# Two transformer layers with experts, token routing and windowed attention

A Trainium2 kernel in Tile, and a series of changes to it. Each change is traced through the code, then its result is given.

The first layer normalises 2048 tokens, accumulates linear-attention products over the tokens in four PSUM tiles, and then runs per-block heads, shared units and sixteen weighted experts. The second layer picks 256 tokens by a threshold search over counts in `routing`, runs them through a small attention and MLP block, and applies windowed attention to every token. The windowed part loops over query blocks `Q` and head groups `g`: PE fills score tiles from `ps_s`, ACT takes their exponential into `pt` or `acc_pool`, and PE sums values into `av` while V, G and PE collect the denominators. Each unit's `values` and `gathered` are emitted one unit late, and the generator `ending` spreads the division and the output projection over the following units. Tracked dependencies and the slots of each tag order the engines.

## The inputs

The reference program's inputs, by name, type and shape:

~~~text
L0_attn_hidden_states: float32 [1, 2048, 512]
L0_attn_q_w: float32 [512, 512]
L0_attn_q_b: float32 [512]
L0_attn_k_w: float32 [512, 512]
L0_attn_k_b: float32 [512]
L0_attn_v_w: float32 [512, 512]
L0_attn_v_b: float32 [512]
L0_attn_o_w: float32 [512, 512]
L0_attn_o_b: float32 [512]
L0_ffn_sw1: float32 [256, 512]
L0_ffn_swg: float32 [256, 512]
L0_ffn_sw2: float32 [512, 256]
L0_ffn_rw1: float32 [16, 256, 128]
L0_ffn_rwg: float32 [16, 256, 128]
L0_ffn_rw2: float32 [16, 128, 256]
L0_ffn_Wg: float32 [16, 512]
L0_ffn_Wdown: float32 [128, 512]
L0_ffn_Wup: float32 [512, 128]
L0_ffn_biases: float32 [16]
L1_attn_w_qkv: float32 [512, 1536]
L1_attn_w_out: float32 [512, 512]
L1_attn_q_gamma: float32 [32]
L1_attn_k_gamma: float32 [32]
L1_ffn_w_router: float32 [512]
L1_ffn_wq: float32 [512, 2048]
L1_ffn_bq: float32 [2048]
L1_ffn_wk: float32 [512, 1024]
L1_ffn_bk: float32 [1024]
L1_ffn_wv: float32 [512, 1024]
L1_ffn_bv: float32 [1024]
L1_ffn_wo: float32 [2048, 512]
L1_ffn_w_gate: float32 [512, 2048]
L1_ffn_w_up: float32 [512, 2048]
L1_ffn_w_down: float32 [2048, 512]
L1_ffn_ln1_w: float32 [512]
L1_ffn_ln2_w: float32 [512]
~~~

## The kernel

This version passes the check below. Parts that the changes do not touch are left out, as marked.

~~~python
import math
from contextlib import ExitStack
from itertools import chain
import numpy as np
import concourse.bass as bass
import concourse.tile as tile
from concourse import mybir
from concourse._compat import with_exitstack
from concourse.masks import make_block_diagonal, make_identity
F32 = mybir.dt.float32
BF16 = mybir.dt.bfloat16
AF = mybir.ActivationFunctionType
ALU = mybir.AluOpType
AX = mybir.AxisListType
PSUM = bass.MemoryType.PSUM
P = 128
T = 2048
NT = T // P
D = 512
NC = D // P
HEADS, HD = 16, 32
TB = 512
NTB = T // TB
E, TOPK, LAT, HID = 16, 8, 128, 256
WIN = 1024
NWB = WIN // P + 1
K2 = T // 8
NH2, NKV2, HD2 = 16, 8, 128
INTER = 2048
NEG = -1e30
LOW = -3e38
@with_exitstack
def two_layer_kernel(ctx: ExitStack, tc: tile.TileContext, a: dict, out: bass.AP):
    nc = tc.nc
    V, S, G, PE = nc.vector, nc.scalar, nc.gpsimd, nc.tensor
    cpool = ctx.enter_context(tc.tile_pool(name="consts", bufs=1))
    keep = ctx.enter_context(tc.tile_pool(name="keep", bufs=1))
    def const(shape, name, pool=cpool, dtype=F32):
        return pool.tile(shape, dtype, tag=name, name=name)
# ... lines 40 to 54 left out
    res_d = tc.dram_tile([T, D], F32, name="res_d")
    def load(eng, dst, src):
        eng.dma_start(out=dst, in_=src)
    def layernorm_stats(pool, dst, src, name):
        st = pool.tile([P, 6], F32, tag="bnst", name=name)
        V.bn_stats(out=st, in_=src)
        V.bn_aggr(out=dst, in_=st)
    def rsqrt_into(dst, var, eps, scale=1.0):
        S.activation(dst, var, AF.Sqrt, bias=eps, scale=scale)
        V.reciprocal(dst, dst)
    def normed(first, xr, pool):
        n = len(xr)
        mean = mv2[:, first : first + n, 0]
        rs = pool.tile([P, 4], F32, tag="rs2", name=f"rs2_{first}")
        sb = pool.tile([P, 2, 4], F32, tag="sb2", name=f"sb2_{first}")
# ... lines 70 to 72 left out
        for i, xt in enumerate(xr):
            t = first + i
            rows = slice(t * P, (t + 1) * P)
            xn = pool.tile([P, D], F32, tag="xn2", name=f"xn2_{t}")
            V.tensor_scalar(xn, xt, mv2[:, t, 0:1], rs[:, i : i + 1], ALU.subtract, ALU.mult)
            load(nc.sync, xn_d[rows, :], xn)
            sj = pool.tile([P, D], F32, tag="sj", name=f"sj_{t}", bufs=1)
# ... lines 80 to 86 left out
    def transpose4(pool, src_of, dst, name, copy, tag="tr"):
        tp = pool.tile([P, NC, P], F32, tag=tag, name=name)
        for c in range(NC):
            PE.transpose(tp[:, c, :], src_of(c), ident)
        copy(dst, tp)
    def vcopy(o, i):
        V.tensor_copy(o, i)
    def scopy(o, i):
        S.copy(o, i)
    wq_in = ExitStack()
    wq_pool = wq_in.enter_context(tc.tile_pool(name="wqp", bufs=1, side="right"))
# ... lines 98 to 100 left out
    with ExitStack() as l0:
        xp = xp_in.enter_context(tc.tile_pool(name="xp", bufs=1, side="right"))
        w0 = l0.enter_context(tc.tile_pool(name="w0", bufs=1))
        def weight(name, shape, src, pool=w0):
            t = const(shape, name, pool)
            load(nc.sync, t, src)
            return t
# ... lines 108 to 113 left out
        with ExitStack() as p1:
            w1 = p1.enter_context(tc.tile_pool(name="w1", bufs=1))
            wk1 = p1.enter_context(tc.tile_pool(name="wk1", bufs=2))
            ps_kv = p1.enter_context(tc.tile_pool(name="ps_kv", bufs=1, space=PSUM))
            ps1 = p1.enter_context(tc.tile_pool(name="ps1", bufs=2, space=PSUM))
            kc = "(c p) o -> p c o"
            x = {}
            def load_x(t):
                x[t] = wk1.tile([P, D], F32, tag="x", name=f"x_{t}", bufs=8)
                load(nc.sync, x[t], a["x"][t * P : (t + 1) * P, :])
# ... lines 124 to 154 left out
            def stats(lo, hi):
                for t in range(lo, hi):
                    layernorm_stats(wk1, mv[:, t, :], x[t], f"st_{t}")
                rsqrt_into(rstd[:, lo:hi], mv[:, lo:hi, 1], eps5)
            stats(0, 1)
            stats(1, 4)
            def gates(b):
                parts = ps1.tile([P, TB], F32, tag="mm", name=f"pgp_{b}")
# ... lines 163 to 167 left out
                gp = wk1.tile([P, TB], F32, tag="gp", name=f"gp_{b}", bufs=1)
                scopy(gp, parts)
                pg = ps1.tile([P, 4, E], F32, tag="tr", name=f"pg_{b}")
# ... lines 171 to 175 left out
            def ranked(b):
# ... lines 177 to 179 left out
                sc = wk1.tile([P, 4, E], F32, tag="sc", name=f"sc_{b}", bufs=1)
                V.tensor_tensor(sc, pr, rb.unsqueeze(1).to_broadcast([P, 4, E]), ALU.add)
                for i in range(4):
                    other = sc[:, i, :].unsqueeze(1).to_broadcast([P, E, E])
                    own = sc[:, i, :].unsqueeze(2).to_broadcast([P, E, E])
                    gt = wk1.tile([P, E, E], F32, tag="gt", name=f"gt_{b}_{i}")
                    eq = wk1.tile([P, E, E], F32, tag="eq", name=f"eq_{b}_{i}")
# ... lines 187 to 191 left out
            gx = [ps_kv.tile([P, D], F32, tag=f"gx{g}", name=f"gx{g}") for g in range(NC)]
            def gathered(t, kk, xn):
                for g in range(NC):
                    PE.matmul(
                        gx[g], kk[:, g * P : (g + 1) * P], xn, start=t == 0, stop=t == NT - 1
                    )
            before = None
            for t in range(NT):
# ... lines 200 to 225 left out
                xn = wk1.tile([P, D], F32, tag="xn", name=f"xn_{t}", bufs=3)
# ... lines 227 to 234 left out
                pk = ps1.tile([P, D], F32, tag="mm", name=f"pk_{t}")
                for c in range(NC):
                    PE.matmul(pk, xt[:, c, :], k_wT[:, c, :], start=c == 0, stop=c == NC - 1)
                kk = wk1.tile([P, D], F32, tag="kk", name=f"kk_{t}")
                V.tensor_tensor(kk, pk, kb, ALU.add)
                ke = wk1.tile([P, D], F32, tag="ke", name=f"ke_{t}")
# ... lines 241 to 252 left out
            for g in range(NC):
                gs.append(wk1.tile([P, D], F32, tag="gs", name=f"gs_{g}", bufs=4))
                (vcopy if g % 2 else scopy)(gs[g], gx[g])
            gates(NTB - 1)
            def turned_g(g):
                gT = wk1.tile([P, NC, P], F32, tag="ke", name=f"gT_{g}")
                transpose4(
                    ps1, lambda c: gs[g][:, c * P : (c + 1) * P], gT, f"trg_{g}",
                    scopy,
                )
                return gT
            gT = turned_g(0)
            for g in range(NC):
                cols = slice(g * P, (g + 1) * P)
                this, gT = gT, turned_g(g + 1) if g < NC - 1 else None
                kv = ps1.tile([P, P + 1], F32, tag="mm", name=f"kv_{g}")
# ... lines 269 to 273 left out
                ks = wk1.tile([P, 1], F32, tag="ks", name=f"ks_{g}")
# ... lines 275 to 279 left out
        with ExitStack() as p3:
            wk = p3.enter_context(tc.tile_pool(name="wk3", bufs=2, reuse_waits="tile"))
            ps_acc = p3.enter_context(
                tc.tile_pool(name="ps_acc", bufs=1, space=PSUM, reuse_waits="tile")
            )
            ps = p3.enter_context(tc.tile_pool(name="ps3", bufs=7, space=PSUM, reuse_waits="tile"))
            def mm(name):
                return ps.tile([P, TB], F32, tag="mm", name=name)
            def glu(pa, pg, dst, name):
                r = wk.tile([P, TB], F32, tag="r", name=f"r_{name}")
                S.activation(r, pg, AF.Relu)
                S.activation(r, r, AF.Square)
                V.tensor_tensor(dst, pa, r, ALU.mult)
            class Head:
                def __init__(self, b):
                    self.b = b
                    self.atT = wk.tile([P, NC, TB], F32, tag="atT", name=f"atT_{b}")
                    self.sh = wk.tile([P, 2, TB], F32, tag="sh", name=f"sh_{b}")
                def projected(self, g):
# ... lines 299 to 305 left out
                    qe = wk.tile([P, TB], F32, tag="qe", name=f"qe_{b}_{g}")
                    V.tensor_scalar(qe, pq, q_b[:, g : g + 1], 0.0, ALU.add, ALU.min)
                    qr = wk.tile([P, TB], F32, tag="qr", name=f"qr_{b}_{g}")
# ... lines 309 to 312 left out
                def divided(self, g, qe, qr):
                    b = self.b
                    pz = mm(f"pz_{b}_{g}")
                    PE.matmul(pz, bdz[:, g, :], qe, start=True, stop=True)
                    V.tensor_scalar_add(qr, pz, 1e-6)
                    V.reciprocal(qr, qr)
                    V.tensor_tensor(self.atT[:, g, :], qe, qr, ALU.mult)
                def latent(self):
                    b = self.b
                    pl = mm(f"pl_{b}")
                    for c in range(NC):
                        PE.matmul(
                            pl, WdT[:, c, :], xnT[b][:, c, :], start=c == 0, stop=c == NC - 1
                        )
                    self.xl = wk.tile([P, TB], F32, tag="xl", name=f"xl_{b}")
                    scopy(self.xl, pl)
                def shared(self, j):
                    b = self.b
                    hb = slice(j * P, (j + 1) * P)
                    pa, pg = mm(f"sa_{b}_{j}"), mm(f"sg_{b}_{j}")
                    for wT, pp in ((swgT, pg), (sw1T, pa)):
                        for c in range(NC):
                            PE.matmul(
                                pp, wT[:, c, hb], xnT[b][:, c, :],
                                start=c == 0, stop=c == NC - 1,
                            )
                    glu(pa, pg, self.sh[:, j, :], f"s{b}_{j}")
                def steps(self):
                    last = self.projected(0)
                    yield
# ... lines 343 to 354 left out
            def expert_weights():
# ... lines 356 to 361 left out
                for q in range(NTB):
# ... lines 363 to 367 left out
                    ws = wk.tile([E, TB], F32, tag="xw", name=f"ws_{q}", bufs=3)
                    scopy(ws, wp)
                    load(nc.sync, w_d[:, q * TB : (q + 1) * TB], ws)
            def folded():
                for g in range(NC):
                    pb = mm(f"pb_{g}")
                    PE.transpose(pb[:, 0:P], bd[:, g, :], ident)
                    scopy(bd[:, g, :], pb[:, 0:P])
                for g in range(NC):
                    pw = mm(f"pw_{g}")
                    PE.matmul(pw, bd[:, g, :], o_wT[:, g, :], start=True, stop=True)
                    scopy(o_wT[:, g, :], pw)
# ... lines 380 to 388 left out
            for b in range(NTB):
# ... lines 390 to 393 left out
                acc = ps_acc.tile([P, TB], F32, tag="acc", name=f"acc_{b}")
                late = []
                def gathered(behind):
                    while len(late) > behind:
                        e, j, h = late.pop(0)
                        PE.matmul(
                            acc, rw2T[:, j, e, :], h,
                            start=e == 0 and j == 0, stop=e == E - 1 and j == 1,
                        )
                for e in range(E):
                    xw = wk.tile([P, TB], F32, tag="xw", name=f"xw_{b}_{e}", bufs=3)
# ... lines 405 to 408 left out
                    for j in range(2):
# ... lines 410 to 414 left out
                        h = wk.tile([P, TB], F32, tag="h", name=f"h_{b}_{e}_{j}", bufs=4)
# ... lines 416 to 421 left out
                accT = wk.tile([P, TB], F32, tag="accT", name=f"accT_{b}", bufs=1)
                scopy(accT, acc)
                if b == NTB - 1:
                    xp_in.close()
                    def pool(name, bufs):
                        return p4.enter_context(
                            tc.tile_pool(name=name, bufs=bufs, side="right", reuse_waits="tile")
                        )
                    w4, xq, xt4 = pool("w4", 1), pool("xq", 3), pool("xt4", 3)
                    xnq = {}
                    def load_xn(t):
                        xnq[t] = xq.tile([P, D], F32, tag="xn", name=f"xnq_{t}")
                        load(nc.sync, xnq[t], xn_d[t * P : (t + 1) * P, :])
                    def turned(t, pool, tag):
                        xn = xnq.pop(t)
                        if t + 2 < NT:
                            load_xn(t + 2)
                        xnt = xt4.tile([P, NC, P], F32, tag="xnt", name=f"xnt_{t}")
                        transpose4(
                            pool, lambda c: xn[:, c * P : (c + 1) * P], xnt, f"tr2_{t}", scopy, tag
                        )
                        return xnt
# ... lines 444 to 451 left out
                for i in range(TB // P):
                    t = b * (TB // P) + i
                    xr.append(wk.tile([P, D], F32, tag="xr", name=f"xr_{t}", bufs=4))
                    load(nc.sync, xr[i], res_d[t * P : (t + 1) * P, :])
                for i in range(TB // P):
                    t = b * (TB // P) + i
                    tok = slice(i * P, (i + 1) * P)
                    if t == NT - 1:
                        xnt = turned(0, ps, "mm")
                    po = mm(f"po_{b}_{i}")
                    for g in range(NC):
                        PE.matmul(po, atT[:, g, tok], o_wT[:, g, :], start=g == 0, stop=False)
                    for j in range(2):
                        PE.matmul(po, sh[:, j, tok], sw2T[:, j, :], start=False, stop=False)
                    PE.matmul(po, accT[:, tok], WuT, start=False, stop=True)
                    V.tensor_tensor(xr[i], po, xr[i], ALU.add)
                    layernorm_stats(wk, mv2[:, t, :], xr[i], f"st2_{t}")
                    if b == NTB - 1:
# ... lines 470 to 472 left out
    l1 = ctx.enter_context(tc.tile_pool(name="l1", bufs=1, reuse_waits="tile"))
    ident_b = const([P, P], "ident_b", l1, BF16)
    G.tensor_copy(ident_b, ident)
    mask = const([P, 3, P], "mask", l1)
    maskT = const([P, 2, P], "maskT", l1)
    maskT_b = const([P, 2, P], "maskT_b", l1, BF16)
    mask_b = const([P, 3, P], "mask_b", l1, BF16)
    for m in (mask, maskT):
        G.memset(m, 0.0)
    for m, step, mult in (
        (mask[:, 0, :], 1, -1), (mask[:, 2, :], -1, 1), (maskT[:, 0, :], -1, 1), (maskT[:, 1, :], 1, -1)
    ):
        G.affine_select(
            out=m, in_=m, pattern=[[step, P]], compare_op=ALU.is_ge, fill=NEG, base=0,
            channel_multiplier=mult,
        )
    G.tensor_copy(mask_b, mask)
    G.tensor_copy(maskT_b, maskT)
    ones_b = const([P, P], "ones_b", l1, BF16)
    G.memset(ones_b, 1.0)
    ones_f = const([P, HD], "ones_f", l1)
    G.memset(ones_f, 1.0)
    idx = const([P, 2], "idx", l1, mybir.dt.int32)
    zero = const([P, 1], "zero", l1)
    listed = const([P, 2, 2], "listed", l1)
    xs = const([P, 2, D], "xs", l1)
    rope2 = const([P, 2, P], "rope2", l1)
    row_d = tc.dram_tile([P, NT], F32, name="row_d")
    v_d = tc.dram_tile([T, D], F32, name="v_d")
    list_d = [tc.dram_tile([K2 + T, 2], F32, name=f"list_d{n}") for n in range(4)]
    qkv = ctx.enter_context(tc.tile_pool(name="qkv", bufs=1, reuse_waits="tile"))
    qT = const([P, NC, T], "qT", qkv)
    kT = const([P, NC, T], "kT", qkv)
    negT = const([P, NC, T], "negT", qkv, BF16)
    parts, mxs, nms = [], [], []
    for n in range(2):
        pn = const([P, NC, 4, HD], f"parts{n}", l1, BF16)
        G.memset(pn, 0.0)
        parts.append(pn)
        mxs.append(const([P, NC, 4, 3], f"mx{n}", l1))
        nms.append(const([P, NC, 4, 2], f"nm{n}", l1))
    def maxima(i, ps_a):
        nb = min(i + 1, NWB)
        kb0 = i + 1 - nb
        nch = -(-nb // 4)
        mx, nm, pn = mxs[i % 2], nms[i % 2], parts[i % 2]
        for g in range(NC):
            lo = 0
            for c in range(nch):
# ... lines 522 to 525 left out
                pS = ps_a.tile([P, 4, 4 * P], F32, tag="a", name=f"pa_{i}_{g}_{c}")
# ... lines 527 to 548 left out
        def turn(pool, tag):
            tn = pool.tile([P, NC, P], BF16, tag=tag, name=f"tn_{i}")
            for g in range(NC):
                PE.transpose(tn[:, g, :], pn[:, g].rearrange("p h d -> p (h d)"), ident_b)
            scopy(negT[:, :, i * P : (i + 1) * P], tn)
        yield turn
    class Steps:
        def __init__(self, ps_a):
            self.ps_a, self.pool, self.tag, self.rate = ps_a, None, None, 0.0
            self.steps, self.now, self.owed, self.done, self.turn = iter(()), -1, 0.0, 0, None
        def place(self, pool, tag, rate):
            self.pool, self.tag, self.rate = pool, tag, rate
        def some(self, below=NT, weight=1.0):
            self.owed += self.rate * weight
            while self.owed >= 1.0 - 1e-6:
                if not self.one(below):
                    self.owed = 0.0
                else:
                    self.owed -= 1.0
# ... lines 568 to 583 left out
        def turned(self):
            if self.turn is not None:
                self.turn(self.pool, self.tag)
                self.turn = None
        def rest(self):
            while self.one():
                pass
    def rows_of(j):
        return bass.IndirectOffsetOnAxis(ap=idx[:, j : j + 1], axis=0)
    def gather(dst, src, j):
        G.indirect_dma_start(out=dst, out_offset=None, in_=src[:, :], in_offset=rows_of(j))
    tight = dict(space=PSUM, reuse_waits="tile")
    NSTEPS = sum(NC * -(-min(i + 1, NWB) // 4) for i in range(NT))
    pa_in = ExitStack()
    ps_a = pa_in.enter_context(tc.tile_pool(name="ps_a", bufs=1, **tight))
    early = Steps(ps_a)
    with p4:
        wka, r5, wk = pool("wka", 2), pool("r5", 1), pool("wk4", 2)
        ps = p4.enter_context(tc.tile_pool(name="ps4", bufs=3, **tight))
        ps_t = p4.enter_context(tc.tile_pool(name="ps_t4", bufs=1, **tight))
# ... lines 604 to 606 left out
        HH = HD // 2
# ... lines 608 to 620 left out
        def normed_qk(t, pp):
            qk = wk.tile([P, 2, HEADS, HD], F32, tag="qk", name=f"qk_{t}")
            t1 = wka.tile([P, 2, HEADS, HD], F32, tag="t1", name=f"t1_{t}")
            rr = wka.tile([P, 2, HEADS], F32, tag="rr", name=f"rr_{t}")
# ... lines 625 to 628 left out
            for j in range(2):
                V.tensor_tensor(
                    qk[:, j], pp[j].rearrange("p (h d) -> p h d", d=HD),
                    rr[:, j].unsqueeze(2).to_broadcast([P, HEADS, HD]), ALU.mult,
                )
            rope = V if t == NT - 1 else G
            rope.tensor_tensor(
                t1, qk, cosg[:, t].unsqueeze(2).to_broadcast([P, 2, HEADS, HD]), ALU.mult
            )
            t2 = wka.tile([P, 2, HEADS, HD], F32, tag="t2", name=f"t2_{t}")
            for lo, s0 in ((0, HH), (HH, 0)):
                rope.tensor_tensor(
                    t2[:, :, :, lo : lo + HH], qk[:, :, :, s0 : s0 + HH],
                    sing[:, t, :, lo : lo + HH].unsqueeze(2).to_broadcast([P, 2, HEADS, HH]),
                    ALU.mult,
                )
            rope.tensor_tensor(qk, t1, t2, ALU.add)
            return qk
        def turned_qk(t, qk, j):
            dst = (qT, kT)[j]
            transpose4(
                ps_t, lambda g: qk[:, j, 4 * g : 4 * g + 4, :].rearrange("p h d -> p (h d)"),
                dst[:, :, t * P : (t + 1) * P], f"trqk_{t}_{j}", scopy,
            )
        def routing():
            after = const([P, P], "after", r5)
            G.memset(after, 1.0)
            G.affine_select(
                out=after, in_=after, pattern=[[1, P]], compare_op=ALU.is_gt, fill=0.0,
                base=0, channel_multiplier=-1,
            )
            ones = const([P, P], "ones", r5)
            G.memset(ones, 1.0)
            tokc = const([P, NT, 2], "tokc", r5)
            G.iota(tokc[:, :, 0], pattern=[[P, NT]], base=0, channel_multiplier=1,
                   allow_small_or_imprecise_dtypes=True)
            G.tensor_copy(tokc[:, :, 1], score)
            empty = const([P, 2, 2], "empty", r5)
# ... lines 667 to 670 left out
            def small(name, n=NT, dtype=F32):
                return const([P, n], name, r5, dtype)
            STEPS = (512, 4, 1)
            steps = const([P, 3], "steps", r5)
            for k, step in enumerate(STEPS):
                G.iota(steps[:, k : k + 1], pattern=[[0, 1]], base=step, channel_multiplier=step,
                       allow_small_or_imprecise_dtypes=True)
# ... lines 678 to 692 left out
            def read(src, name):
                dst = wk.tile(src.shape, F32, tag="read", name=name)
                scopy(dst, src)
                return dst
            def largest(m, first, name):
                load(nc.sync, row_d, m)
                row = r5.tile([P, NT * P], F32, tag="row", name=f"row_{name}")
                load(nc.sync, row, row_d.rearrange("p t -> (p t)").partition_broadcast(P))
                base = small(f"base_{name}", 1)
                G.memset(base, float(first))
                for _ in range(4):
                    yield
                for k, step in enumerate(STEPS):
                    thr = wk.tile([P, 1], F32, tag="thr", name=f"thr_{name}{k}")
                    S.activation(thr, steps[:, k : k + 1], AF.Identity, bias=base)
                    ge = r5.tile([P, NT * P], BF16, tag="ge", name=f"ge_{name}{k}")
                    cnt = wk.tile([P, 1], F32, tag="cnt", name=f"cnt_{name}{k}")
                    V.tensor_scalar(ge, row, thr, None, ALU.is_ge, ALU.add, accum_out=cnt)
                    V.tensor_scalar(cnt, cnt, K2 - 0.5, None, ALU.is_ge)
                    yield
                    yield
                    pc = ps_t.tile([P, 1], F32, tag="tr", name=f"pc_{name}{k}")
                    PE.matmul(pc, ones, cnt, start=True, stop=True)
                    S.activation(base, pc, AF.Identity, bias=base, scale=float(step))
                    yield
                return base
            th = yield from largest(hi, -32768, "h")
            low, above = small("low"), small("above")
            G.tensor_scalar(low, hi, th, None, ALU.is_equal)
            G.tensor_tensor(low, low, lo, ALU.mult)
            G.tensor_scalar(above, hi, th, 1e6, ALU.is_gt, ALU.mult)
            G.tensor_tensor(low, above, low, ALU.add)
            tl = yield from largest(low, 1, "l")
            same, inc, turn = small("same"), small("inc"), small("turn")
            G.tensor_scalar(above, low, tl, None, ALU.is_gt)
            G.tensor_scalar(same, low, tl, None, ALU.is_equal)
            def in_front(which, more, name):
# ... lines 730 to 739 left out
                pl = ps_t.tile([P, NT], F32, tag="tr", name=name)
# ... lines 741 to 765 left out
            for n in range(4):
                place = wka.tile([P, 2 * HEADS], mybir.dt.int32, tag="rr", name=f"place_{n}")
# ... lines 768 to 778 left out
            lists = xt4.tile([P, 4, 2, 2], F32, tag="xnt", name="lists")
# ... lines 780 to 786 left out
            tok = xt4.tile([P, 2], F32, tag="xnt", name="tok")
# ... lines 788 to 794 left out
            nil = xt4.tile([P, 1], F32, tag="xnt", name="nil")
# ... lines 796 to 801 left out
        for t in range(NT):
            pp = []
            for j in range(3):
                pj = ps.tile([P, D], F32, tag="pj", name=f"p{j}_{t}")
# ... lines 806 to 824 left out
            vt = wk.tile([P, D], F32, tag="vt", name=f"vt_{t}")
# ... lines 826 to 835 left out
    with ExitStack() as p5:
        f5 = p5.enter_context(tc.tile_pool(name="f5", bufs=1, side="right", reuse_waits="tile"))
        fw = p5.enter_context(tc.tile_pool(name="fw", bufs=5, side="right", reuse_waits="tile"))
        wk = p5.enter_context(tc.tile_pool(name="wk6", bufs=2, side="right", reuse_waits="tile"))
        ps = p5.enter_context(tc.tile_pool(name="ps6", bufs=4, **tight))
        late = early
        late.place(ps, "mm", (NSTEPS - late.done) / 182.0)
        def stream(src, name):
            t = fw.tile([P, NC, D], F32, tag="fw", name=name)
            load(nc.sync, t, src.rearrange("(c p) o -> p c o", p=P))
            return t
# ... lines 847 to 852 left out
        def rms_norm_T(src, which, name):
            hT = wk.tile([P, NC, K2], F32, tag="hT", name=f"hT_{name}", bufs=1)
            for j in range(2):
                ss = wk.tile([P, 1], F32, tag="ss", name=f"ss_{name}_{j}")
                h = wk.tile([P, D], F32, tag="qv", name=f"hn_{name}_{j}", bufs=1)
# ... lines 858 to 860 left out
                tp = ps.tile([P, NC, P], F32, tag="mm", name=f"trh_{name}_{j}")
# ... lines 862 to 868 left out
        def project(hT, wt, j, bias, dst, name):
            pj = ps.tile([P, D], F32, tag="mm", name=name)
            for c in range(NC):
                PE.matmul(
                    pj, hT[:, c, j * P : (j + 1) * P], wt[:, c, :], start=c == 0, stop=c == NC - 1
                )
                if c % 2:
                    late.some(weight=1.7)
            V.tensor_tensor(dst, pj, bias, ALU.add)
        hT = rms_norm_T(xs, 0, "a")
        NHC = D // HD2
        HH2 = HD2 // 2
        def rope_project(w_in, b_in, ch, dst, name):
            cs = slice(ch * D, (ch + 1) * D)
            wt = stream(w_in[:, cs], f"{name}w_{ch}")
            bt = wk.tile([P, D], F32, tag="bt", name=f"{name}b_{ch}")
            load(nc.sync, bt, b_in[cs].partition_broadcast(P))
            for j in range(2):
                qv = wk.tile([P, NHC, HD2], F32, tag="qv", name=f"{name}v_{ch}_{j}", bufs=1)
# ... lines 888 to 890 left out
                r1 = wk.tile([P, NHC, HD2], F32, tag="r1", name=f"{name}r1_{ch}_{j}", bufs=2)
                r2 = wk.tile([P, NHC, HD2], F32, tag="r2", name=f"{name}r2_{ch}_{j}", bufs=1)
# ... lines 893 to 905 left out
        def turn():
            if turning:
                turning.pop(0)()
        def rope_projected(*args):
            for later in rope_project(*args):
                turn()
                turning.append(later)
        for ch in range(NKV2 // NHC):
            rope_projected(a["wk"], a["bk"], ch, k2T[:, ch * NHC : (ch + 1) * NHC, :], "k2")
        def values():
            for ch in range(NKV2 * HD2 // D):
                cs = slice(ch * D, (ch + 1) * D)
                wt = stream(a["wv"][:, cs], f"v2w_{ch}")
                bt = wk.tile([P, D], F32, tag="bt", name=f"v2b_{ch}")
                load(nc.sync, bt, a["bv"][cs].partition_broadcast(P))
                for j in range(2):
                    project(hT, wt, j, bt, v2[:, j, cs], f"v2p_{ch}_{j}")
                    turn()
        oT = f5.tile([P, NH2, K2], F32, tag="big", name="oT")
        def queries(ch):
            q2T = wk.tile([P, NHC, K2], F32, tag="q2T", name=f"q2T_{ch}")
            rope_projected(a["wq"], a["bq"], ch, q2T, "q2")
            return q2T
        def attend(ch, q2T):
            rep = NH2 // NKV2
            probs = []
            for j in range(2):
                n = (j + 1) * P
                nm = f"{ch}_{j}"
                pr = wk.tile([P, NHC, K2], F32, tag="pr", name=f"pr_{nm}")
                mx = wk.tile([P, 2, NHC], F32, tag="mx2", name=f"mx2_{nm}")
                for h0 in range(0, NHC, 2):
                    pS = ps.tile([P, 2, K2], F32, tag="mm", name=f"s2_{nm}_{h0}")
# ... lines 939 to 963 left out
            for j in range(2):
                nm = f"{ch}_{j}"
                pT = []
                for b in range(j + 1):
                    pT.append(wk.tile([P, NHC, P], F32, tag="pT", name=f"pT_{nm}_{b}"))
# ... lines 969 to 973 left out
                po = ps.tile([P, NHC, P], F32, tag="mm", name=f"o2_{nm}")
# ... lines 975 to 986 left out
        def attended(ch):
            wt = stream(a["wo"][ch * D : (ch + 1) * D, :], f"wo_{ch}")
            for i in range(NC):
                h = ch * NC + i
                for j in range(2):
                    PE.matmul(
                        pa[j], oT[:, h, j * P : (j + 1) * P], wt[:, i, :],
                        start=h == 0, stop=h == NH2 - 1,
                    )
                late.some(weight=1.7)
# ... lines 997 to 1006 left out
        pa = [ps.tile([P, D], F32, tag="mm", name=f"pao_{j}") for j in range(2)]
# ... lines 1008 to 1015 left out
        NFC = INTER // D
        act = f5.tile([P, INTER // P, K2], F32, tag="big", name="act")
        for ch in range(NFC):
# ... lines 1019 to 1021 left out
            for i in range(NC):
                fs = slice(i * P, (i + 1) * P)
                pg = ps.tile([P, K2], F32, tag="mm", name=f"mg_{ch}_{i}")
# ... lines 1025 to 1027 left out
                pu = ps.tile([P, K2], F32, tag="mm", name=f"mu_{ch}_{i}")
# ... lines 1029 to 1031 left out
                sg = wk.tile([P, K2], F32, tag="sg", name=f"sg_{ch}_{i}")
                S.activation(sg, pg, AF.Silu)
                V.tensor_tensor(act[:, ch * NC + i, :], pu, sg, ALU.mult)
        pm = [ps.tile([P, D], F32, tag="mm", name=f"pm_{j}") for j in range(2)]
# ... lines 1036 to 1046 left out
        gate = wk.tile([P, 2], F32, tag="sg", name="gate")
        S.activation(gate, listed[:, :, 1], AF.Exp, scale=-1.0)
        V.tensor_scalar_add(gate, gate, 1.0)
        V.reciprocal(gate, gate)
# ... lines 1051 to 1058 left out
    vo_pool = ctx.enter_context(
        tc.tile_pool(name="vo_pool", bufs=1, side="right", reuse_waits="tile")
# ... lines 1061 to 1066 left out
        )
    w_out = const([P, NC, D], "w_out", vo_pool)
    load(nc.sync, w_out, a["w_out"].rearrange("(c p) o -> p c o", p=P))
    pt = ctx.enter_context(tc.tile_pool(name="pt", bufs=8, reuse_waits="tile"))
    acc_pool = ctx.enter_context(tc.tile_pool(name="acc_pool", bufs=2, reuse_waits="tile"))
    wk = ctx.enter_context(tc.tile_pool(name="wk7", bufs=2, reuse_waits="tile"))
    ps_s = ctx.enter_context(tc.tile_pool(name="ps_s", bufs=3, **tight))
    ps_v = ctx.enter_context(tc.tile_pool(name="ps_v7", bufs=1, **tight))
    QT = 4
    def units(Q):
        one = [
            (kb, max(QT * Q, kb), min(QT * Q + QT - 1, kb + NWB - 1))
            for kb in range(max(0, QT * Q - NWB + 1), QT * Q + QT)
        ]
        whole = [[u] for u in one if u[2] - u[1] == QT - 1]
        part = [u for u in one if u[2] - u[1] < QT - 1]
        tails = [u for u in part if u[1] == QT * Q]
        heads = {u[1]: u for u in part if u[1] > QT * Q}
        both = [[u, heads.pop(u[2] + 1)] for u in tails]
        whole.sort(key=lambda u: (u[0][0] != QT * Q, u[0][0] + NWB - 1 == u[0][2]))
        return whole + both + [[u] for u in heads.values()]
    def probabilities(g, unit, name, base):
        q0, q1 = unit[0][1] * P, (unit[-1][2] + 1) * P
        n = q1 - q0
        pS = [
            ps_s.tile([P, 2, QT * P], F32, tag="s", name=f"ps_{name}_{hp}") for hp in range(2)
        ]
        for m, (kb, t0, t1) in enumerate(unit):
            for h in range(4):
                r = slice(h * HD, (h + 1) * HD)
                PE.matmul(
                    pS[h // 2][:, h % 2, t0 * P - q0 : (t1 + 1) * P - q0],
                    kT[r, g, kb * P : (kb + 1) * P], qT[r, g, t0 * P : (t1 + 1) * P],
                    start=m == 0, stop=False, skip_group_check=True,
                )
        edge = unit[0][2] == unit[0][0] + NWB - 1
        causal = unit[-1][1] == unit[-1][0]
        spots = []
        if edge and causal and len(unit) == 2:
            spots = [(unit[0][2], 0, 2)]
        else:
            spots += [(unit[0][2], 0, 1)] if edge else []
            spots += [(unit[-1][1], 1, 2)] if causal else []
        for h in range(4):
            r = slice(h * HD, h * HD + 2)
            PE.matmul(
                pS[h // 2][:, h % 2, :n], ones_b[r, :], negT[r, g, q0:q1], start=False,
                stop=not spots, skip_group_check=True,
            )
        for m, (tile_, m0, m1) in enumerate(spots):
            s = slice(tile_ * P - q0, tile_ * P - q0 + (m1 - m0) * P)
            for h in range(4):
                PE.matmul(
                    pS[h // 2][:, h % 2, s], ident_b,
                    maskT_b[:, m0:m1, :].rearrange("p m k -> p (m k)"), start=False,
                    stop=m == len(spots) - 1, skip_group_check=True,
                )
        got = []
        for hp in range(2):
            if base:
                pT = acc_pool.tile([P, 2, QT * P], F32, tag=f"acc{hp}", name=f"acc_{name}_{hp}")
            else:
                pT = pt.tile([P, 2, QT * P], F32, tag="pt", name=f"pt_{name}_{hp}")
            S.activation(pT[:, :, :n], pS[hp][:, :, :n], AF.Exp)
            got.append(pT)
        return got
    def output(i, aT, j0):
        rows = slice(i * P, (i + 1) * P)
        res = wk.tile([P, D], F32, tag="res", name=f"res_{i}")
        load(nc.sync, res, res_d[rows, :])
        po = ps_s.tile([P, D], F32, tag="s", name=f"po_{i}")
        for g in range(NC):
            PE.matmul(
                po, aT[:, g, j0 : j0 + P], w_out[:, g, :], start=g == 0, stop=g == NC - 1
            )
        o = wk.tile([P, D], F32, tag="o", name=f"o_{i}")
        V.tensor_tensor(o, po, res, ALU.add)
        load(nc.sync, out[rows, :], o)
    class Group:
        def __init__(self, Q, g, aT):
            self.Q, self.g, self.aT, self.us = Q, g, aT, units(Q)
            self.av = self.sm = None
            self.acc = []
        def summed(self, n):
            if (self.Q, self.g) == (NT // QT - 1, NC - 1) and n == len(self.us) - 2:
                return True
            return self.Q > 1 and n == len(self.us) - 1
        def values(self, n, got):
            Q, g, unit = self.Q, self.g, self.us[n]
            if n == 0:
                self.av = ps_v.tile([P, QT * P], F32, tag="av", name=f"av_{Q}_{g}")
            q0, o = unit[0][1] * P, QT * Q * P
            for kb, t0, t1 in unit:
                for h in range(4):
                    hs = slice((4 * g + h) * HD, (4 * g + h + 1) * HD)
                    PE.matmul(
                        self.av[h * HD : (h + 1) * HD, t0 * P - o : (t1 + 1) * P - o],
                        vs[kb // 4][:, kb % 4, hs], got[h // 2][:, h % 2, t0 * P - q0 : (t1 + 1) * P - q0],
                        start=n == 0, stop=n == len(self.us) - 1 and kb == unit[-1][0],
                        skip_group_check=True,
                    )
            if n == len(self.us) - 1:
                scopy(self.aT[:, g, :], self.av)
        def sums(self, got, q0, q1, last):
            first = self.sm is None
            if first:
                self.sm = ps_v.tile([P, QT * P], F32, tag="sm", name=f"sm_{self.Q}_{self.g}")
            for h in range(4):
                PE.matmul(
                    self.sm[h * HD : (h + 1) * HD, q0:q1], ones_f,
                    got[h // 2][:, h % 2, : q1 - q0], start=first, stop=last,
                    skip_group_check=True,
                )
        def gathered(self, n, got):
            unit, o = self.us[n], QT * self.Q * P
            q0, q1 = unit[0][1] * P - o, (unit[-1][2] + 1) * P - o
            if n == 0:
                self.acc = got
            elif self.summed(n):
                self.sums(got, q0, q1, False)
            else:
                eng = G if n % 2 else V
                for hp in range(2):
                    part = self.acc[hp][:, :, q0:q1]
                    eng.tensor_tensor(part, part, got[hp][:, :, : q1 - q0], ALU.add)
        def ending(self):
            Q, g, aT = self.Q, self.g, self.aT
            for _ in range(3):
                yield
            self.sums(self.acc, 0, QT * P, True)
            for j in range(QT):
                js = slice(j * P, (j + 1) * P)
                V.reciprocal(self.sm[:, js], self.sm[:, js])
                V.tensor_tensor(aT[:, g, js], aT[:, g, js], self.sm[:, js], ALU.mult)
                if j % 2:
                    yield
            if g == NC - 1:
                for j in range(QT):
                    output(QT * Q + j, aT, j * P)
                    yield
    pending, ending = None, iter(())
    order = [(Q, g) for g in range(NC) for Q in (2, 0)]
    order += [(Q, g) for Q in (1, 3) for g in range(NC)]
    outputs = {}
    for Q, g in order:
        if g == 0:
            outputs[Q] = wk.tile([P, NC, QT * P], F32, tag="aT", name=f"aT_{Q}")
        group = Group(Q, g, outputs[Q])
        for n, unit in enumerate(group.us):
            name = f"{Q}_{g}_{n}"
            got = probabilities(g, unit, name, n == 0)
            if (Q, g, n) == (2, 0, 1):
                early.place(ps_s, "s", 0.0)
                early.turned()
            if pending is not None:
                pending[0].values(*pending[1:])
                pending[0].gathered(*pending[1:])
                if pending[1] == len(pending[0].us) - 1:
                    for _ in ending:
                        pass
                    ending = pending[0].ending()
            next(ending, None)
            pending = (group, n, got)
    group.values(*pending[1:])
    group.gathered(*pending[1:])
    for _ in ending:
        pass
    for _ in group.ending():
        pass
def _rope(n, dim):
    inv = (np.float32(1.0) / np.float32(10000.0) ** (np.arange(0, dim, 2, dtype=np.float32) / np.float32(dim))).astype(np.float32)
    ang = np.arange(n, dtype=np.float32)[:, None] * inv[None, :]
    return np.cos(ang).astype(np.float32), np.sin(ang).astype(np.float32)
def _layouts(inputs):
# ... lines 1241 to 1255 left out
    for n in ("ln1_w", "ln2_w"):
        d[n] = g[f1 + n].reshape(NC, P).T
    cos, sin = _rope(T, HD)
    d["cos1"] = np.concatenate([cos, cos], 1)
    d["sin1"] = np.concatenate([-sin, sin], 1)
# ... lines 1261 to 1264 left out
def kernel(**inputs):
# ... lines 1266 to 1269 left out
    for name, w in _layouts(inputs).items():
        arrays[f"in_{name}"] = w
        aps[name] = nc.dram_tensor(
            f"in_{name}", w.shape, mybir.dt.from_np(w.dtype), kind="ExternalInput"
        ).ap()
    out = nc.dram_tensor("out_0", (T, D), F32, kind="ExternalOutput").ap()
# ... lines 1276 to 1280 left out
~~~

## The check

Each version is built for the chip and then run in the instruction-level simulator with its race detector on. The run must end, and the outputs must be finite and agree with the reference within bounds. A version can fail by a data race (a PSUM bank conflict among them), a semaphore race, a deadlock, NaN or inf, wrong values, a read of memory that it has not written, or a refusal by the build. The simulator fills memory that was never written with NaN and refuses most reads of bytes that still belong to an earlier tile. Tile gives a tile its slot at its first write; tiles of one tag take their slots in the order in which the code first writes them, while other ready work may be reordered; a deadlock over slots is found when the kernel is built.

## Change 1, to the kernel above

~~~diff
--- before.py
+++ after.py
@@ -645,10 +645,10 @@
             rope.tensor_tensor(qk, t1, t2, ALU.add)
             return qk
         def turned_qk(t, qk, j):
-            dst = (qT, kT)[j]
+            dst, cp = ((qT, scopy), (kT, vcopy))[j]
             transpose4(
                 ps_t, lambda g: qk[:, j, 4 * g : 4 * g + 4, :].rearrange("p h d -> p (h d)"),
-                dst[:, :, t * P : (t + 1) * P], f"trqk_{t}_{j}", scopy,
+                dst[:, :, t * P : (t + 1) * P], f"trqk_{t}_{j}", cp,
             )
         def routing():
             after = const([P, P], "after", r5)
@@ -704,7 +704,7 @@
                     yield
                 for k, step in enumerate(STEPS):
                     thr = wk.tile([P, 1], F32, tag="thr", name=f"thr_{name}{k}")
-                    S.activation(thr, steps[:, k : k + 1], AF.Identity, bias=base)
+                    V.tensor_tensor(thr, steps[:, k : k + 1], base, ALU.add)
                     ge = r5.tile([P, NT * P], BF16, tag="ge", name=f"ge_{name}{k}")
                     cnt = wk.tile([P, 1], F32, tag="cnt", name=f"cnt_{name}{k}")
                     V.tensor_scalar(ge, row, thr, None, ALU.is_ge, ALU.add, accum_out=cnt)
@@ -713,7 +713,7 @@
                     yield
                     pc = ps_t.tile([P, 1], F32, tag="tr", name=f"pc_{name}{k}")
                     PE.matmul(pc, ones, cnt, start=True, stop=True)
-                    S.activation(base, pc, AF.Identity, bias=base, scale=float(step))
+                    V.scalar_tensor_tensor(base, pc, float(step), base, ALU.mult, ALU.add)
                     yield
                 return base
             th = yield from largest(hi, -32768, "h")
~~~

The change moves the PSUM copy into `kT`, the addition that forms `thr`, and the in-place update of `base` from the scalar engine to the vector engine. Two things are to be checked: whether `base` is updated from `pc` only after `thr` of the same step has read it, and whether each `tr` tile in `ps_t` keeps its contents until its copy into `qT` or `kT` has ended.

`base` is a `[P, 1]` tile in `r5`, filled by `G.memset(base, float(first))`. In each of the three steps `V.tensor_tensor(thr, steps[:, k : k + 1], base, ALU.add)` reads it. `thr` feeds the `V.tensor_scalar` that yields `cnt`, `cnt` feeds the matmul into `pc`, and `V.scalar_tensor_tensor` reads `pc`. The update therefore stands behind the read through data that passes over PE, and the next `thr` stands behind the update because it reads `base`. The value is still `pc` times `step` plus `base`. The Trainium skill, page "PSUM — Partial Sum Buffer", lets a vector instruction take one tensor input from PSUM; here that is `pc` alone.

Each `tr` tile of `transpose4` is 4 * 128 * 4 B = 2 KiB, one bank, and `ps_t` has one slot. Four transposes write it and one copy reads it. The next `tr` tile gets the slot at its first write, after that copy has ended, on ACT or on V. `vcopy` needs only its own four transposes, so every wait points to earlier code.

Verdict: it passes the check.

Result: the version passed the check.

## Change 2, on top of change 1

~~~diff
--- before.py
+++ after.py
@@ -1067,7 +1067,7 @@
         )
     w_out = const([P, NC, D], "w_out", vo_pool)
     load(nc.sync, w_out, a["w_out"].rearrange("(c p) o -> p c o", p=P))
-    pt = ctx.enter_context(tc.tile_pool(name="pt", bufs=8, reuse_waits="tile"))
+    pt = ctx.enter_context(tc.tile_pool(name="pt", bufs=6, reuse_waits="tile"))
     acc_pool = ctx.enter_context(tc.tile_pool(name="acc_pool", bufs=2, reuse_waits="tile"))
     wk = ctx.enter_context(tc.tile_pool(name="wk7", bufs=2, reuse_waits="tile"))
     ps_s = ctx.enter_context(tc.tile_pool(name="ps_s", bufs=3, **tight))
@@ -1130,7 +1130,7 @@
             S.activation(pT[:, :, :n], pS[hp][:, :, :n], AF.Exp)
             got.append(pT)
         return got
-    def output(i, aT, j0):
+    def output(i, aT, j0, pool, tag):
         rows = slice(i * P, (i + 1) * P)
         res = wk.tile([P, D], F32, tag="res", name=f"res_{i}")
         load(nc.sync, res, res_d[rows, :])
@@ -1139,9 +1139,13 @@
             PE.matmul(
                 po, aT[:, g, j0 : j0 + P], w_out[:, g, :], start=g == 0, stop=g == NC - 1
             )
+            if g == 1:
+                yield
         o = wk.tile([P, D], F32, tag="o", name=f"o_{i}")
         V.tensor_tensor(o, po, res, ALU.add)
         load(nc.sync, out[rows, :], o)
+        yield
+    ready = []
     class Group:
         def __init__(self, Q, g, aT):
             self.Q, self.g, self.aT, self.us = Q, g, aT, units(Q)
@@ -1200,17 +1204,17 @@
                 V.tensor_tensor(aT[:, g, js], aT[:, g, js], self.sm[:, js], ALU.mult)
                 if j % 2:
                     yield
+            for _ in range(min(2, len(ready))):
+                yield from output(*ready.pop(0), ps_v, "sm")
             if g == NC - 1:
-                for j in range(QT):
-                    output(QT * Q + j, aT, j * P)
-                    yield
+                ready.extend((QT * Q + j, aT, j * P) for j in range(QT))
     pending, ending = None, iter(())
     order = [(Q, g) for g in range(NC) for Q in (2, 0)]
     order += [(Q, g) for Q in (1, 3) for g in range(NC)]
     outputs = {}
     for Q, g in order:
         if g == 0:
-            outputs[Q] = wk.tile([P, NC, QT * P], F32, tag="aT", name=f"aT_{Q}")
+            outputs[Q] = wk.tile([P, NC, QT * P], F32, tag="aT", name=f"aT_{Q}", bufs=3)
         group = Group(Q, g, outputs[Q])
         for n, unit in enumerate(group.us):
             name = f"{Q}_{g}_{n}"
@@ -1220,10 +1224,12 @@
                 early.turned()
             if pending is not None:
                 pending[0].values(*pending[1:])
-                pending[0].gathered(*pending[1:])
-                if pending[1] == len(pending[0].us) - 1:
+                last = pending[1] == len(pending[0].us) - 1
+                if last:
                     for _ in ending:
                         pass
+                pending[0].gathered(*pending[1:])
+                if last:
                     ending = pending[0].ending()
             next(ending, None)
             pending = (group, n, got)
@@ -1233,6 +1239,9 @@
         pass
     for _ in group.ending():
         pass
+    for args in ready:
+        for _ in output(*args, ps_s, "s"):
+            pass
 def _rope(n, dim):
     inv = (np.float32(1.0) / np.float32(10000.0) ** (np.arange(0, dim, 2, dtype=np.float32) / np.float32(dim))).astype(np.float32)
     ang = np.arange(n, dtype=np.float32)[:, None] * inv[None, :]
~~~

The change cuts `pt` to six slots, gives `aT` three, makes `output` a generator fed from `ready`, and drains `ending` before the last `gathered`. Two things are to be checked: whether a `po` held in `ps_s` across a `yield` leaves `probabilities` the two `s` slots it needs, and whether each `aT` slot stays intact until the outputs queued on it have read it.

`probabilities` takes two `s` tiles, whose last reader is the `AF.Exp` activation emitted in the same call. `output` takes a third for `po` and stops after `g == 1`, before `V.tensor_tensor(o, po, res, ALU.add)`. `yield from` runs outputs one after another and only one `ending` is live, so at most one `po` is unfinished and 3 - 1 = 2 slots remain. Each slot has banks of its own, so the half sum is untouched. In `pt`, the pending unit and the new one need four of six slots.

An `aT` tile is 4 * 512 * 4 B = 8 KiB; two `pt` tiles of 4 KiB pay for the third slot. `aT_2`, `aT_0` and `aT_1` take the three. `aT_3` is first written by the `scopy` of group (3, 0), emitted when (3, 1) starts. The outputs of `Q` = 2 run two in the ending of (0, 3) and two in that of (1, 0), drained when (1, 2) starts. All readers of that slot stand earlier, and the copy waits for them. The closing loop emits the last four outputs.

Verdict: it passes the check.

Result: the version passed the check.

## Change 3, to the kernel above

~~~diff
--- before.py
+++ after.py
@@ -474,20 +474,28 @@
     ident_b = const([P, P], "ident_b", l1, BF16)
     G.tensor_copy(ident_b, ident)
     mask = const([P, 3, P], "mask", l1)
-    maskT = const([P, 2, P], "maskT", l1)
-    maskT_b = const([P, 2, P], "maskT_b", l1, BF16)
+    NQ = P + 3 * HD
+    maskT_q = const([P, 2, NQ], "maskT_q", l1, BF16)
+    ident_q = const([P, NQ], "ident_q", l1, BF16)
     mask_b = const([P, 3, P], "mask_b", l1, BF16)
-    for m in (mask, maskT):
+    for m in (mask, maskT_q, ident_q):
         G.memset(m, 0.0)
-    for m, step, mult in (
-        (mask[:, 0, :], 1, -1), (mask[:, 2, :], -1, 1), (maskT[:, 0, :], -1, 1), (maskT[:, 1, :], 1, -1)
-    ):
+    for m, step, mult in ((mask[:, 0, :], 1, -1), (mask[:, 2, :], -1, 1)):
         G.affine_select(
             out=m, in_=m, pattern=[[step, P]], compare_op=ALU.is_ge, fill=NEG, base=0,
             channel_multiplier=mult,
         )
     G.tensor_copy(mask_b, mask)
-    G.tensor_copy(maskT_b, maskT)
+    for h in range(4):
+        r = slice(h * HD, (h + 1) * HD)
+        for m, step, compare, fill in (
+            (maskT_q[r, 0, :], -1, ALU.is_ge, NEG), (maskT_q[r, 1, :], 1, ALU.is_ge, NEG),
+            (ident_q[r, :], -1, ALU.not_equal, 1.0),
+        ):
+            G.affine_select(
+                out=m, in_=m, pattern=[[step, NQ]], compare_op=compare, fill=fill,
+                base=-step * 3 * HD, channel_multiplier=-step,
+            )
     ones_b = const([P, P], "ones_b", l1, BF16)
     G.memset(ones_b, 1.0)
     ones_f = const([P, HD], "ones_f", l1)
@@ -1115,12 +1123,15 @@
             )
         for m, (tile_, m0, m1) in enumerate(spots):
             s = slice(tile_ * P - q0, tile_ * P - q0 + (m1 - m0) * P)
-            for h in range(4):
-                PE.matmul(
-                    pS[h // 2][:, h % 2, s], ident_b,
-                    maskT_b[:, m0:m1, :].rearrange("p m k -> p (m k)"), start=False,
-                    stop=m == len(spots) - 1, skip_group_check=True,
-                )
+            for q in range(4):
+                cols = slice((3 - q) * HD, (3 - q) * HD + P)
+                for h in range(4):
+                    r = slice(h * HD, (h + 1) * HD)
+                    PE.matmul(
+                        pS[h // 2][:, h % 2, s], ident_q[r, cols],
+                        maskT_q[r, m0:m1, cols], start=False,
+                        stop=m == len(spots) - 1 and q == 3, skip_group_check=True,
+                    )
         got = []
         for hp in range(2):
             if base:
~~~

The change builds shifted bf16 tables `maskT_q` and `ident_q` in each 32-partition group and adds each mask through four matmuls per head on that head's rows. Two things are to be checked: whether `ident_q[r, cols]` and `maskT_q[r, m0:m1, cols]` sum over `q` to the former mask, and whether the unflattened `maskT_q` operand matches the output slice of `pS` in shape and order.

`NQ` is 128 + 96 = 224, and for row p of a 32-row group the affine value is `step` * (j - 96 - p). `cols` starts at 96 - 32q, so its column k has j - 96 = k - 32q. `ident_q[r, cols]` is then 1 where k = 32q + p. `maskT_q[r, 0, cols]` is `NEG` where k > 32q + p, and `maskT_q[r, 1, cols]` where k < 32q + p. These are rows 32q to 32q + 31 of the identity and of the two former masks, whichever head's group holds them. Over `q` = 0 to 3 all 128 rows are added once, and `stop` falls on `q == 3`.

The moving operand is 32 rows by `m1 - m0` by 128, with blocks 224 elements apart. It streams block by block, k within each `m`, 128 or 256 columns, which is the column order of `s`.

Each head's half of `pS` is 512 fp32, one bank. `kT[r]`, `ones_b[r, :]` and `ident_q[r, cols]` of that head start at partition 32h, so within a `pS` tile one bank sees one row group. The tables take 1344 B where 1536 B stood.

Verdict: it passes the check.

Result: the version passed the check.

## Change 4, to the kernel above

~~~diff
--- before.py
+++ after.py
@@ -1115,12 +1115,14 @@
             )
         for m, (tile_, m0, m1) in enumerate(spots):
             s = slice(tile_ * P - q0, tile_ * P - q0 + (m1 - m0) * P)
-            for h in range(4):
-                PE.matmul(
-                    pS[h // 2][:, h % 2, s], ident_b,
-                    maskT_b[:, m0:m1, :].rearrange("p m k -> p (m k)"), start=False,
-                    stop=m == len(spots) - 1, skip_group_check=True,
-                )
+            for k in range(4):
+                for q in range(4):
+                    h, r = (q + k) % 4, slice(q * HD, (q + 1) * HD)
+                    PE.matmul(
+                        pS[h // 2][:, h % 2, s], ident_b[r, :],
+                        maskT_b[r, m0:m1, :].rearrange("p m k -> p (m k)"), start=False,
+                        stop=m == len(spots) - 1 and k == 3, skip_group_check=True,
+                    )
         got = []
         for hp in range(2):
             if base:
~~~

The change splits each mask matmul into four 32-row matmuls over `ident_b[r, :]` and `maskT_b[r]`, rotating the heads across the row groups. Two things are to be checked: whether each head's region of `pS` receives all four row groups once before its `stop`, and whether matmuls from different row groups never write one PSUM bank of `pS` at the same time.

In round `k` row group `q` goes to head `(q + k) % 4`. Head h thus receives group (h - k) % 4 for `k` = 0 to 3, which is every group once, and `stop` falls on `k == 3`. The four 32-row products of `ident_b[r, :]` and `maskT_b[r, ...]` sum to the former mask.

Each half of a `pS` tile is 512 fp32, one bank, so head 1 owns the second bank of `pS[0]`. In round 0, `q` = 1 writes it from row group 1. In round 1, `q` = 0 writes the same 128 columns from row group 0. Two matmuls to other heads lie between, and no instruction of another engine on which the later one would wait.

The Trainium skill, page "TensorE: Matmul & The Clock Gate", states that matmuls of different row groups run concurrently, starting about 4 ns apart, while 128 columns stream for 53 ns. Its page "PSUM — Partial Sum Buffer" states that different row tiles must not write one bank at the same time. Both outputs cover all 128 partitions, so every quadrant of that bank collides, on a chip too.

Verdict: it fails with a data race.

Result: the version failed with a data race.

~~~text
PsumBankConflict: PSUM bank conflict (core 0): PE WRITE(ps_2_0_0_0_6921) and the earlier PE WRITE(ps_2_0_0_0_6921) both use PSUM bank 1, partitions 0-31, and nothing orders them: the earlier instruction is PE instruction #3239 and engine PE is only synchronized with PE instructions through #3223. PSUM collision: two Tensor Engine matmuls from different row tiles (stationary operands at SBUF partitions 32 and 0, tiling mode 32x128) write the same PSUM bank quadrant (partitions 0-127 and 0-127) without ordering. The PE array runs different row tiles of one tiling mode concurrently; on trn2 this is NRT error 1004 (PSUM_COLLISION) at 4 or more fp32 columns per matmul and silently wrong sums at 1-2 columns. Order the two with a semaphore wait, or put them on different banks. (neuron-cc's scheduler fences such pairs, in a pass concourse does not run; Tile serializes the accesses to each PSUM bank.)
[cut]
~~~

## Change 5, on top of change 2

~~~diff
--- before.py
+++ after.py
@@ -1134,7 +1134,7 @@
         rows = slice(i * P, (i + 1) * P)
         res = wk.tile([P, D], F32, tag="res", name=f"res_{i}")
         load(nc.sync, res, res_d[rows, :])
-        po = ps_s.tile([P, D], F32, tag="s", name=f"po_{i}")
+        po = pool.tile([P, D], F32, tag=tag, name=f"po_{i}")
         for g in range(NC):
             PE.matmul(
                 po, aT[:, g, j0 : j0 + P], w_out[:, g, :], start=g == 0, stop=g == NC - 1
~~~

The change takes `po` in `output` from the `pool` and `tag` passed in, which is `sm` of `ps_v` inside `ending` and `s` of `ps_s` at the tail. Two things are to be checked: whether the single `sm` slot passes between `self.sm` and `po` without a circular wait, and whether the outputs left in `ready` for the tail find free `s` slots.

Tag `sm` of `ps_v` has one slot and now carries `self.sm` and `po`, each 2 KiB, one bank. In `ending` the sums fill `self.sm`, four pairs of `V.reciprocal` and `V.tensor_tensor` read it, and only then does `po` get a matmul. `yield from` finishes that `po` before the next begins.

A later `self.sm` is first written in its own ending or in the `gathered` of the last unit of a group with `Q` > 1. Both stand after the loop that drains `ending`. Group (3, 3) starts one unit sooner, in the iteration of `n` = 8; by then the ending of (3, 2), with five yields and an empty `ready`, has been advanced eight times. At every first write all readers of the slot are earlier code, so no circle forms.

`ready` gets four entries each from (2, 3), (0, 3), (1, 3) and (3, 3). Endings (0, 3), (1, 0), (1, 1), (1, 2), (3, 0) and (3, 1) pop two each, leaving the four of `Q` = 3. In the tail no scores follow, each `output` runs to its end, and one of three `s` slots is enough.

Verdict: it passes the check.

Result: the version passed the check.

## Change 6, on top of change 2

~~~diff
--- before.py
+++ after.py
@@ -645,10 +645,10 @@
             rope.tensor_tensor(qk, t1, t2, ALU.add)
             return qk
         def turned_qk(t, qk, j):
-            dst, cp = ((qT, scopy), (kT, vcopy))[j]
+            dst = (qT, kT)[j]
             transpose4(
                 ps_t, lambda g: qk[:, j, 4 * g : 4 * g + 4, :].rearrange("p h d -> p (h d)"),
-                dst[:, :, t * P : (t + 1) * P], f"trqk_{t}_{j}", cp,
+                dst[:, :, t * P : (t + 1) * P], f"trqk_{t}_{j}", scopy,
             )
         def routing():
             after = const([P, P], "after", r5)
@@ -1134,7 +1134,7 @@
         rows = slice(i * P, (i + 1) * P)
         res = wk.tile([P, D], F32, tag="res", name=f"res_{i}")
         load(nc.sync, res, res_d[rows, :])
-        po = ps_s.tile([P, D], F32, tag="s", name=f"po_{i}")
+        po = pool.tile([P, D], F32, tag=tag, name=f"po_{i}")
         for g in range(NC):
             PE.matmul(
                 po, aT[:, g, j0 : j0 + P], w_out[:, g, :], start=g == 0, stop=g == NC - 1
~~~

The change returns the `kT` copy in `turned_qk` to `scopy` and takes `po` in `output` from the `pool` and `tag` passed in. Two things are to be checked: whether both `tr` copies into `qT` and `kT` end before the `ps_t` slot is rewritten, and whether a `po` in the single `sm` slot is released before a later `self.sm` needs it.

`transpose4` fills one `tr` tile of 4 * 128 * 4 B = 2 KiB with four transposes, and `scopy` reads all of it, for `qT` at `j` = 0 and for `kT` at `j` = 1. `ps_t` has one slot. Whichever `tr` tile comes next gets the slot at its first write, after that copy has ended. Each copy waits only for its own transposes, so the chain runs forward. Moving it to ACT changes no value, and the matmuls that read `kT` in `probabilities` depend on it.

A `po` in `sm` is released by `V.tensor_tensor(o, po, res, ALU.add)`. An ending with two outputs has 3 + 2 + 4 = 9 yields. Group (1, 0) has eight units, so the ending of (0, 3) is then left with a half-summed `po`. The loop over `ending` finishes it at the start of (1, 1), before the last `gathered` and before the next ending starts its `self.sm`. Only (3, 3) opens `sm` sooner, when the ending of (3, 2), with no outputs, is already exhausted. Every release stands before the write that needs it.

Verdict: it passes the check.

Result: the version passed the check.

## Change 7, on top of change 2

~~~diff
--- before.py
+++ after.py
@@ -1134,7 +1134,7 @@
         rows = slice(i * P, (i + 1) * P)
         res = wk.tile([P, D], F32, tag="res", name=f"res_{i}")
         load(nc.sync, res, res_d[rows, :])
-        po = ps_s.tile([P, D], F32, tag="s", name=f"po_{i}")
+        po = pool.tile([P, D], F32, tag=tag, name=f"po_{i}")
         for g in range(NC):
             PE.matmul(
                 po, aT[:, g, j0 : j0 + P], w_out[:, g, :], start=g == 0, stop=g == NC - 1
@@ -1224,12 +1224,10 @@
                 early.turned()
             if pending is not None:
                 pending[0].values(*pending[1:])
-                last = pending[1] == len(pending[0].us) - 1
-                if last:
+                pending[0].gathered(*pending[1:])
+                if pending[1] == len(pending[0].us) - 1:
                     for _ in ending:
                         pass
-                pending[0].gathered(*pending[1:])
-                if last:
                     ending = pending[0].ending()
             next(ending, None)
             pending = (group, n, got)
@@ -1239,9 +1237,6 @@
         pass
     for _ in group.ending():
         pass
-    for args in ready:
-        for _ in output(*args, ps_s, "s"):
-            pass
 def _rope(n, dim):
     inv = (np.float32(1.0) / np.float32(10000.0) ** (np.arange(0, dim, 2, dtype=np.float32) / np.float32(dim))).astype(np.float32)
     ang = np.arange(n, dtype=np.float32)[:, None] * inv[None, :]
~~~

The change takes `po` from the `pool` and `tag` passed in, puts the last `gathered` back before the draining of `ending`, and removes the closing loop over `ready`. Two things are to be checked: whether every output queued in `ready` is still emitted, so that all of `out` is written, and whether `self.sm` and `po` share the single `sm` slot without a circular wait.

`ready` gets four entries at the end of each ending with `g == NC - 1`, after that ending has popped up to two. (2, 3) queues four; (0, 3) pops two and queues four; (1, 0), (1, 1) and (1, 2) pop the six that remain. (1, 3) queues four, which (3, 0) and (3, 1) pop. (3, 2) finds the list empty. The ending of (3, 3) also finds it empty and only then runs `ready.extend` for `Q` = 3. With the closing loop removed, no line follows that pops these four. Their `output` generators are never made, and row blocks 12 to 15 of `out`, rows 1536 to 2047, are never written.

The `sm` slot passes on cleanly. An ending with two outputs has nine yields, and those of (3, 0) and (3, 1) are advanced over nine units, so the last `po` is read before the next `gathered` opens `self.sm`. For `Q` = 1, `gathered` never touches `sm`, and the drain comes before the next ending. No wait is circular.

The build ends, but a quarter of the output keeps the simulator's NaN.

Verdict: it produces NaN or inf.

Result: the version produced NaN or inf.

~~~text
output 0 (1, 2048, 512): relative error nan (under 2e-2 is asked for); farthest at (0, 1536, 0): nan for 93.01248931884766; 262144 of 1048576 elements are not finite
~~~
